# A change to a kernel

A Trainium2 kernel in raw Bass. Each change is traced through the code before it is run; then its result is given, and at the end why.

## The inputs

From the reference program:

~~~python
kernel_name = 'mk_recurrent_d2_jaxref_r8_cbd5b3'
~~~

The reference program's inputs, by name, type and shape:

~~~text
L0_attn_hidden_states: float32 [2, 1024, 128]
L0_attn_Wq: float32 [128, 128]
L0_attn_bq: float32 [128]
L0_attn_Wk: float32 [128, 128]
L0_attn_bk: float32 [128]
L0_attn_Wv: float32 [128, 128]
L0_attn_bv: float32 [128]
L0_attn_Wo: float32 [128, 128]
L0_attn_bo: float32 [128]
L0_attn_rel_emb: float32 [257, 8]
L0_attn_M: float32 [16, 8, 8]
L0_attn_z: float32 [16, 8]
L0_attn_gate_alpha: float32 []
L0_ffn_gate_w: float32 [32, 128]
L0_ffn_gate_bias: float32 [32]
L0_ffn_w_gate: float32 [32, 64, 128]
L0_ffn_w_up: float32 [32, 64, 128]
L0_ffn_w_down: float32 [32, 128, 64]
L0_ffn_sh_gate: float32 [128, 128]
L0_ffn_sh_up: float32 [128, 128]
L0_ffn_sh_down: float32 [128, 128]
L1_attn_Wqkv: float32 [128, 384]
L1_attn_Wproj: float32 [128, 128]
L1_attn_lambda_q1: float32 [64]
L1_attn_lambda_k1: float32 [64]
L1_attn_lambda_q2: float32 [64]
L1_attn_lambda_k2: float32 [64]
L1_ffn_Wqkv: float32 [6, 128, 3072]
L1_ffn_q_scale: float32 [6, 64]
L1_ffn_k_scale: float32 [6, 64]
L1_ffn_Wo: float32 [6, 1024, 128]
L1_ffn_ln_g: float32 [6, 128]
L1_ffn_ln_b: float32 [6, 128]
L1_ffn_W1: float32 [6, 128, 682]
L1_ffn_b1: float32 [6, 682]
L1_ffn_W2: float32 [6, 341, 128]
L1_ffn_b2: float32 [6, 128]
~~~

## The kernel

This version passes the check below. Parts that the changes do not touch are left out, as marked.

~~~python
from contextlib import ExitStack
import concourse.bass as bass
from concourse import mybir
F32 = mybir.dt.float32
BF16 = mybir.dt.bfloat16
ALU = mybir.AluOpType
ACT = mybir.ActivationFunctionType
AX = mybir.AxisListType
P = 128
B, S, D = 2, 1024, 128
T = B * S
NT = T // P
CH = 512
# ... lines 14 to 17 left out
HD = 8
# ... lines 19 to 52 left out
    def ps(self, name, shape, dt=F32):
# ... lines 54 to 65 left out
        ps = st.ps("turned", [P, 8, CH])
# ... lines 67 to 127 left out
def stage_project0(nc, d, xnT, qT, vaug, relmax):
    with Stage(nc, "proj0") as st:
# ... lines 130 to 135 left out
        ones = st.sb("ones", [P, S], BF16)
        ps = st.ps("qkv", [P, 8, CH])
# ... lines 138 to 142 left out
        def _(sp):
# ... lines 144 to 149 left out
            for v in range(3):
                sp.dma_start(d["kp"][v, 0:B * H0, KROWS, :], ones[0:B * H0, :]).then_inc(stored, 16)
                sp.dma_start(d["kp"][v, B * H0:, :, :].rearrange("h r s -> (h r) s"),
                             ones[0:2 * (KROWS + 1), :]).then_inc(stored, 16)
# ... lines 154 to 189 left out
        def _(dve):
            link = Chain(dve, chain)
            dve.memset(ones[:], 1.0).then_inc(ones_ready, 1)
# ... lines 193 to 216 left out
def stage_max0(nc, d, ident, qT, relmax):
    NH = B * H0
    with Stage(nc, "max0") as st:
# ... lines 220 to 226 left out
        ps = st.ps("scores", [P, 4, 2 * CH])
        loaded = [st.sem("loaded0"), st.sem("loaded1")]
        zeroed, scored, maxed = st.sem("zeroed"), st.sem("scored"), st.sem("maxed")
        sel_loaded, bound_ready, rows, rows_out = (st.sem("sel_loaded"), st.sem("bound_ready"), st.sem("rows"),
# ... lines 231 to 254 left out
        def _(pe):
# ... lines 256 to 268 left out
            for u in range(ST):
                out = ps[0:NH, 0, u * P:(u + 1) * P]
                pe.matmul(out, mcol[:, u, :], ident[:], start=True, stop=False)
                for b in range(B):
                    cols = slice(b * S + u * P, b * S + (u + 1) * P)
                    pe.matmul(out, relsel[:, 0, b, :], qpos[:, cols], start=False, stop=False)
                    mm = pe.matmul(out, relsel[:, 1, b, :], qneg[:, cols], start=False, stop=(b == B - 1))
                if u % 4 == 3:
                    mm.then_inc(rows, 1)
        @block.scalar
        def _(act):
            for c in range(2):
                act.wait_ge(rows, c + 1)
# ... lines 282 to 303 left out
def stage_attend0(nc, d, vaug):
# ... lines 305 to 310 left out
    with Stage(nc, "att0") as st:
# ... lines 312 to 318 left out
        pr = st.sb("pr", [P, 4, S])
        vh = st.sb("vh", [P, 2, ST, VW])
        ob = st.sb("ob", [P, 2, CH])
        ps = st.ps("ps", [P, 8, CH])
# ... lines 323 to 367 left out
        def _(pool):
# ... lines 369 to 371 left out
            pool.memset(pr[:], 0.0)
# ... lines 373 to 380 left out
        def _(pe):
# ... lines 382 to 391 left out
            def pv(slot, m, n):
                pe.wait_ge(exp_done, n + 3)
                for J in (2 * m, 2 * m + 1):
                    for c in range(2):
                        quad = 32 * (2 * (J % 2) + c)
                        mm = pe.matmul(ps[quad:quad + VW, 6 + slot, :], vh[:, slot, J, :],
                                       pr[:, J % 4, c * CH:(c + 1) * CH], start=(m == 0), stop=(m == ST // 2 - 1),
                                       skip_group_check=True, tile_position=(0, quad))
# ... lines 400 to 435 left out
        def _(act):
# ... lines 437 to 439 left out
            with act.Fori(0, NG) as g:
# ... lines 441 to 445 left out
                with act.Fori(0, G) as h:
                    for J in range(ST):
# ... lines 448 to 450 left out
                        act.activation(pr[:, J % 4, :],
# ... lines 452 to 495 left out
def stage_combine0(nc, d, qT, sT):
    with Stage(nc, "comb0") as st:
# ... lines 498 to 503 left out
        ps = st.ps("ps", [P, 8, CH])
        weights, sums, chain = st.sem("weights"), st.sem("sums"), st.sem("chain")
# ... lines 506 to 510 left out
        def _(sp):
            for dst, src in ((wo, d["woT"]), (bo, d["bo"]), (mrep, d["mrep"]), (z, d["z"]), (blk, d["headblk"])):
                sp.dma_start(dst[:], src).then_inc(weights, 16)
            sp.dma_start(gate[:, 0:1], d["alpha"].partition_broadcast(P)).then_inc(weights, 16)
            for quad in range(2):
                for b in range(B):
                    rows = d["o0"][1 + b * H0:1 + (b + 1) * H0, quad, :, :]
                    sp.dma_start(num[:, quad, b * S:(b + 1) * S], rows[:, 0:HD, :]).then_inc(sums, 16)
                    sp.dma_start(den[:, quad, b * S:(b + 1) * S],
                                 rows[:, HD:HD + 1, :].broadcast_to((H0, HD, S))).then_inc(sums, 16)
        @block.scalar
        def _(act):
            act.wait_ge(weights, 16 * 6)
# ... lines 524 to 541 left out
        def _(dve):
# ... lines 543 to 545 left out
            dve.wait_ge(weights, 16 * 6)
# ... lines 547 to 579 left out
        ps = st.ps("ps", [P, CH])
# ... lines 581 to 643 left out
def stage_experts(nc, d, xnT, sT, xT):
    NP = E_ // 2
    with Stage(nc, "moe") as st:
# ... lines 647 to 650 left out
        ps = st.ps("ps", [P, 4, CH])
# ... lines 652 to 681 left out
        def _(pe):
# ... lines 683 to 688 left out
            def down(slot, c, k, first=False):
                pe.wait_ge(h_scaled, k + 1)
                pe.matmul(acc[:, c, :], w[:, slot, 2, :], h[:, c % 2, :], start=first, stop=False,
                          skip_group_check=True).then_inc(down_done, 1)
# ... lines 693 to 735 left out
        def _(dve):
# ... lines 737 to 749 left out
            for c in range(NC):
                cols = slice(c * CH, (c + 1) * CH)
# ... lines 752 to 773 left out
def stage_masks(nc, d, ident, identb, negmask):
    with Stage(nc, "masks") as st:
        m = st.sb("m", [P, 2, P])
        ones = st.sb("ones", [P, S], BF16)
# ... lines 778 to 780 left out
        def _(sp):
            sp.dma_start(m[:], d["negmask"]).then_inc(loaded, 16)
            sp.wait_ge(ready, 1)
            sp.dma_start(d["ones1"], ones[0:1, :]).then_inc(stored, 16)
            for h in range(2):
                sp.dma_start(d["k1"][:, :, B * NK1 + h, :].rearrange("v e s -> (v e) s"), ones[0:3 * HD, :]
                             ).then_inc(stored, 16)
            for h in range(2 * QPK):
                sp.dma_start(d["q1"][:, :, B * NQ1 + h, :].rearrange("v e s -> (v e) s"), ones[0:3 * HD, :]
# ... lines 790 to 792 left out
        def _(dve):
            dve.memset(ones[:], 1.0).then_inc(ready, 1)
# ... lines 795 to 797 left out
def stage_project1(nc, d, xnT, vaug):
    with Stage(nc, "proj1") as st:
# ... lines 800 to 803 left out
        ps = st.ps("ps", [P, 6, CH])
# ... lines 805 to 860 left out
        def _(act):
# ... lines 862 to 865 left out
            for j, rows in enumerate((P, P, NV)):
                for c in range(NC):
                    act.wait_ge(mm_done, k + 1)
                    act.copy(r0[0:rows, j, c * CH:(c + 1) * CH], ps[0:rows, k % 6, :]).then_inc(mm_used, 1)
# ... lines 870 to 878 left out
        def _(dve):
            link = Chain(dve, chain)
            dve.memset(vaug[:], 1.0).then_inc(ones_ready, 1)
            for j, rows in enumerate((P, P, NV)):
                dve.wait_ge(mm_used, NC * (j + 1))
                split_parts(link, dve, r0[0:rows, j, :], parts[0:rows, j, 0, :], parts[0:rows, j, 1, :],
                            parts[0:rows, j, 2, :], r1[0:rows, :], r2[0:rows, :])
                dve.sem_inc(split_done, 1)
NLOADS = 3 + 4
def load_packed(eng, dst, src, parts, signal):
    blk = n = 0
    while blk < NPACK:
# ... lines 891 to 893 left out
        rows = dst[blk * HD:end * HD]
        eng.dma_start(rows, src[parts[blk]:parts[blk] + end - blk]).then_inc(signal, 16)
# ... lines 896 to 901 left out
PRU = 8
OROW = QPK
# ... lines 904 to 933 left out
def max_steps():
    full = [("full", p, u) for u in range(4, ST) for p in range(PAIRS)]
    diag = [("diag", None, i) for i in range(4)]
    rest = [("ones", None, 0)] + [("twos", None, u) for u in (2, 6)] + [("threes", p, u) for u in (3, 7)
# ... lines 938 to 949 left out
def stage_attention1(nc, d, vaug, ident, identb, negmask):
    NKH = B * NK1
    NB = KROWS + 1
    with Stage(nc, "attn1") as st:
# ... lines 954 to 960 left out
        pr = st.sb("pr", [P, PRU, 2, CH])
        vh = st.sb("vh", [P, 2, ST, VW])
        ob = st.sb("ob", [P, 2, CH])
        ps = st.ps("ps", [P, 8, CH])
# ... lines 965 to 975 left out
        halves = (slice(0, 64), slice(64, 128))
# ... lines 977 to 1025 left out
        def _(pool):
# ... lines 1027 to 1038 left out
            pool.memset(pr[:], 0.0)
# ... lines 1040 to 1059 left out
        def _(pe):
# ... lines 1061 to 1070 left out
            def max_step(kv, slot, i, first=False):
# ... lines 1072 to 1088 left out
                for half in range(2):
                    bank = ps[:, MAXB + (pos + half) % RING, :]
                    rows = halves[half]
                    if kind != "diag":
                        claim(kv, pos + half, first)
                    queries = lambda p, u: qt[rows, slot, p, place(u), :]
                    keys = lambda lo, hi: kh[rows, slot, lo * P:hi * P]
                    if kind == "diag":
                        for b in range(4):
                            mm = pe.matmul(bank[:, b * P:(b + 1) * P], queries(b // 2, 2 * u + b % 2),
                                           keys(2 * u + b % 2, 2 * u + b % 2 + 1), start=False, stop=True,
                                           skip_group_check=True)
                    elif kind == "full":
                        mm = pe.matmul(bank, queries(p, u), keys(0, 4), start=True, stop=True)
                    elif kind == "ones":
# ... lines 1104 to 1114 left out
            def qk(kv, slot, a):
# ... lines 1116 to 1120 left out
                for J, c, at in hidden_parts(a):
                    for e in range(2):
                        pe.matmul(ps[:, 2 * (a % 2) + e, at:at + P], identb[:], negmask[:, 0, :], start=first, stop=True,
                                  skip_group_check=True)
                    first = False
                for J, c, at in PAIR_UNITS[a % 11]:
                    tiles = later_tiles(J, c)
                    for e in range(2):
                        rows = halves[e]
                        mm = pe.matmul(ps[:, 2 * (a % 2) + e, at:at + tiles * P], kh[rows, slot, J * P:(J + 1) * P],
                                       qt[rows, slot, p, 4 * c + 4 - tiles:4 * c + 4, :].rearrange("p u k -> p (u k)"),
                                       start=first, stop=True, skip_group_check=True)
                mm.then_inc(qk_done, 1)
            def pv(kv, slot, g):
# ... lines 1135 to 1140 left out
                for i in PV_UNITS[g % PIECES]:
                    unit = (UNITS * slot + 11 * (g // PIECES) + i) % PRU
                    for J, c, at in PAIR_UNITS[i]:
                        tiles = later_tiles(J, c)
                        for e in range(2):
                            quad = 32 * (2 * e + c)
                            mm = pe.matmul(ps[quad:quad + VW, OUT, (4 - tiles) * P:CH], vh[:, slot % 2, J, :],
                                           pr[:, unit, e, at:at + tiles * P], start=(J == 0), stop=(J == ST - 2 + c),
                                           skip_group_check=True, tile_position=(0, quad))
# ... lines 1150 to 1178 left out
        def _(act):
# ... lines 1180 to 1191 left out
            with act.Fori(0, NKH // 4) as i:
                for s in range(4):
                    kv = 4 * i + s
                    for a in range(UNITS):
                        J, c, at = PAIR_UNITS[a % 11][-1]
                        width = at + later_tiles(J, c) * P
# ... lines 1198 to 1201 left out
                        act.activation(pr[:, (UNITS * s + a) % PRU, :, 0:width],
                                       ps[:, 2 * (a % 2):2 * (a % 2) + 2, 0:width], ACT.Exp, scale=SCALE
# ... lines 1204 to 1212 left out
        def _(dve):
            def reduce_step(kv, slot, i):
# ... lines 1215 to 1217 left out
                for half in range(2):
                    pos = STEP_POS[i] + half
                    bank = ps[:, MAXB + pos % RING, :]
                    heads = slice(2 * half, 2 * half + 2)
# ... lines 1222 to 1227 left out
                    elif kind == "ones":
# ... lines 1229 to 1261 left out
def stage_combine1(nc, d, sT):
    with Stage(nc, "comb1") as st:
# ... lines 1264 to 1268 left out
        ps = st.ps("ps", [P, 4, CH])
        ps2 = st.ps("ps2", [P, 4, CH])
        weights, chain, mixed, y_done, y_copied = (st.sem("weights"), st.sem("chain"), st.sem("mixed"),
# ... lines 1272 to 1276 left out
        def _(sp):
            sp.dma_start(wp[:], d["wproj"]).then_inc(weights, 16)
            for j in range(4):
                sp.dma_start(lam[:, j, :], d["lam"][j].partition_broadcast(P)).then_inc(weights, 16)
            for j in range(2):
                for b in range(B):
                    rows = d["o1"][OROW + b * NQ1:OROW + (b + 1) * NQ1].rearrange("(n j) r s -> j n r s", j=2)[j]
                    sp.dma_start(num[j][:, b * S:(b + 1) * S], rows[:, 0:HD, :]).then_inc(sums[j], 16)
                    sp.dma_start(den[j][:, b * S:(b + 1) * S],
                                 rows[:, HD:HD + 1, :].broadcast_to((NQ1 // 2, HD, S))).then_inc(sums[j], 16)
# ... lines 1287 to 1294 left out
        def _(pe):
            pe.wait_ge(weights, 16 * 5)
            pe.wait_ge(mixed, 4)
            for b in range(B):
                for t in range(ST):
                    rows = num[1][:, b * S + t * P:b * S + (t + 1) * P]
                    mm = pe.matmul(ps[:, 2 * b + t // 4, (t % 4) * P:(t % 4 + 1) * P], rows, wp[:],
# ... lines 1302 to 1310 left out
        def _(dve):
            link = Chain(dve, chain)
            dve.wait_ge(weights, 16 * 5)
# ... lines 1314 to 1334 left out
                                ).then_inc(y_copied, 1)
DEPTH = 6
DH = 64
WIN = 32
GI = 341
GT = (P, P, GI - 2 * P)
QK_SCALE = 8.0
HH = 8
HC = HH * DH
NPAIR = HH // 2
QT = 96
NQT = 11
NTT = S // P
XW = WIN + S + WIN
OUTS = 6
C_G, C_B, C_B2, C_A, C_GATE, NCOL = 0, 1, 2, 3, 6, 9
PROJ_AT = {1: 3, 2: 4, 3: 5, 5: 6, 6: 7}
PROJ_NEXT_AT = {8: 0, 9: 1, 10: 2}
TURN_AT = {0: 1, 1: 2, 3: 3, 4: 4, 5: 5, 7: 6, 8: 7}
TURN_NEXT_AT = {10: 0}
OUT_AT = {3: 0, 5: 1, 7: 2, 9: 3}
def out_width(e):
    return 2 * QT if e < OUTS - 1 else S - (NQT - 1) * QT
def value_parts(t):
    parts = []
    for q in range(NQT):
        lo, hi = max(q * QT - WIN, t * P), min(q * QT + QT, (t + 1) * P)
        if hi > lo:
            parts.append((q, lo - t * P, lo - (q * QT - WIN), hi - lo))
    return parts
def tiled_count(n, t):
    each = sum(len(value_parts(u)) for u in range(t % 2, NTT, 2))
    return each * n + sum(len(value_parts(u)) for u in range(t % 2, t + 1, 2))
def tile_width(t):
    return min(QT, S - t * QT)
def stage_transformer(nc, d, ident, identb, yT):
    with Stage(nc, "tr") as st:
        xs = st.sb("xs", [P, B, XW])
        w = st.sb("w", [P, 2, 3 * HC + NPAIR * P])
        w1 = st.sb("w1", [P, 2 * GI])
        w2 = st.sb("w2", [P, 3, P])
        cols_all = st.sb("cols_all", [P, DEPTH, NCOL])
        col = st.sb("col", [P, NCOL])
        rope = st.sb("rope", [P, 4, NTT, DH])
        scales = st.sb("scales", [P, DEPTH, 4, DH])
        tab = st.sb("tab", [P, 4, NTT, DH])
        mean = st.sb("mean", [P, P])
        ones = st.sb("ones", [P, DH])
        eps = st.sb("eps", [P, 1])
        ln256 = st.sb("ln256", [P, 1])
        floor = st.sb("floor", [P, 2])
        band32 = st.sb("band32", [P, 2, NPAIR * QT])
        band = st.sb("band", [P, 2, NPAIR * QT], BF16)
        sq = st.sb("sq", [P, 2, HC])
        t12 = st.sb("t12", [P, 2, 2, 2, HC])
        ss = st.sb("ss", [P, 2, 2 * HH])
        rn = st.sb("rn", [P, 2, 2 * HH])
        nq = st.sb("nq", [P, 2, 2, HC])
        qT = st.sb("qT", [P, NPAIR, S])
        kT = st.sb("kT", [P, NPAIR, XW])
        va = st.sb("va", [P, 2, HC])
        v = st.sb("v", [P, NQT, HC])
        pr = st.sb("pr", [P, 2, 2, NPAIR * QT])
        rd = st.sb("rd", [P, NPAIR * QT])
        o = st.sb("o", [P, NPAIR, 4 * QT])
        xf = st.sb("xf", [P, 2, CH])
        xc = st.sb("xc", [P, 2, CH])
        sqf = st.sb("sqf", [P, 2, CH])
        rstd = st.sb("rstd", [P, 2, CH])
        xn = st.sb("xn", [P, 2, CH])
        gl = st.sb("gl", [P, 3, CH])
        hid = st.sb("hid", [P, 3, CH])
        ps = st.ps("ps", [P, 8, CH])
        S_ = st.sem
        loaded_const, const_ready, chain = S_("loaded_const"), S_("const_ready"), S_("chain")
        w_loaded = [S_("w_loaded0"), S_("w_loaded1")]
        ffn_loaded, xs_ready, tab_ready = S_("ffn_loaded"), S_("xs_ready"), S_("tab_ready")
        projected, sq_done, rope_done = S_("projected"), S_("sq_done"), S_("rope_done")
        ss_ready, rn_over, rn_log, rn_ready = S_("ss_ready"), S_("rn_over"), S_("rn_log"), S_("rn_ready")
        summed, nq_ready, turned, qk_ready = S_("summed"), S_("nq_ready"), S_("turned"), S_("qk_ready")
# ... lines 1415 to 1422 stand in the diff
        scaled, normed = S_("scaled"), S_("normed")
        up_done, gelu_done, h_ready = S_("up_done"), S_("gelu_done"), S_("h_ready")
# ... lines 1425 to 1430 stand in the diff
        def layers(eng, run):
            run(0, 0, 0, first=True)
            with eng.Fori(0, DEPTH - 1) as L:
                for j in (1, 2, 3):
                    run(4 * L + j, L, j)
                run(4 * L + 4, L + 1, 0)
            for j in (1, 2, 3):
                run(4 * (DEPTH - 1) + j, DEPTH - 1, j, last=(j == 3))
        @block.sync
        def _(sp):
            sp.dma_start(rope[:], d["rope"]).then_inc(loaded_const, 16)
            sp.dma_start(scales[:].rearrange("p l k e -> p (l k e)"),
                         d["qk_scales"].partition_broadcast(P)).then_inc(loaded_const, 16)
            sp.dma_start(cols_all[:], d["col"].rearrange("l p a -> p l a")).then_inc(loaded_const, 16)
            sp.dma_start(band32[:], d["band"]).then_inc(loaded_const, 16)
            def load_half(L, h):
                sp.dma_start(w[:, h, :], d["w_half"][bass.ds(2 * L + h, 1)].rearrange("o p a -> (o p) a")
                             ).then_inc(w_loaded[h], 16)
            def load_ffn(L):
                sp.dma_start(w1[:], d["w1"][bass.ds(L, 1)].rearrange("o p a -> (o p) a")).then_inc(ffn_loaded, 16)
                sp.dma_start(w2[:], d["w2"][bass.ds(L, 1)].rearrange("o p a b -> (o p) a b")
                             ).then_inc(ffn_loaded, 16)
            def tile_values(n, t):
                sp.wait_ge(v_copied, NTT * n + t + 1)
                for q, src, dst, rows in value_parts(t):
                    sp.dma_start(v[dst:dst + rows, q, :], va[src:src + rows, t % 2, :]).then_inc(v_tiled[t % 2], 16)
            def run(n, L, j, first=False, last=False):
                if first:
                    for t in range(3):
                        tile_values(0, t)
                for s in range(NQT):
                    if s == 2 and ((j == 2 and not (isinstance(L, int) and L == DEPTH - 1)) or (j == 0 and not first)):
                        sp.wait_ge(out_done, OUTS * n)
                        load_half(L + 1 if j == 2 else L, 0 if j == 2 else 1)
                    if s == 6 and j == 0 and not first:
                        sp.wait_ge(down_done, 4 * L)
                        load_ffn(L)
                    if s in PROJ_AT:
                        tile_values(n, PROJ_AT[s])
                    if s in PROJ_NEXT_AT and not last:
                        tile_values(n + 1, PROJ_NEXT_AT[s])
            load_half(0, 0)
            load_half(0, 1)
            load_ffn(0)
            sp.wait_ge(const_ready, 2)
            layers(sp, run)
            for t in (NTT - 2, NTT - 1):
                sp.wait_ge(v_tiled[t % 2], 16 * tiled_count(4 * DEPTH - 1, t))
            for h in range(2):
                sp.wait_ge(w_loaded[h], 16 * DEPTH)
            sp.wait_ge(ffn_loaded, 32 * DEPTH)
        @block.tensor
        def _(pe):
            free = [None, None]
            def take(x):
                if free[x] is not None:
                    at_least(pe, *free[x])
            def scores(n, s):
                width = tile_width(s)
                at_least(pe, exp_done, NQT * n + s)
                tile = (QT * s + width - 1) // P
                pe.wait_ge(qk_ready, 2 * (NTT * n + tile) + 2)
                for e in range(2):
                    pe.matmul(ps[:, SC0 + e, 0:NPAIR * QT], identb[:], band[:, 1 if s == 0 else 0, :], start=True,
                              stop=True)
                for p in range(NPAIR):
                    for e in range(2):
                        rows = slice(e * DH, (e + 1) * DH)
                        mm = pe.matmul(ps[:, SC0 + e, p * QT:p * QT + width], kT[rows, p, s * QT:s * QT + P],
                                       qT[rows, p, s * QT:s * QT + width], start=False, stop=True,
                                       skip_group_check=True)
                mm.then_inc(scores_done, 1)
            def project(n, L, j, t):
                h, b = j // 2, j % 2
                g = NTT * n + t
                if t == 0 and b == 0:
                    pe.wait_ge(w_loaded[h], 16 * L + 16)
                if h == 0 and t % 4 == 0:
                    pe.wait_ge(xs_ready, 4 * L + 2 * b + t // 4 + 1)
                for i in range(2):
                    at_least(pe, rope_done, 2 * g - 1 + i)
                    pe.matmul(ps[:, PQ + i, :], xs[:, b, WIN + t * P:WIN + (t + 1) * P],
                              w[:, h, i * HC:(i + 1) * HC], start=True, stop=True).then_inc(projected, 1)
            def values(n, j, t):
                h, b = j // 2, j % 2
                g = NTT * n + t
                take(0)
                pe.matmul(ps[:, X0, :], xs[:, b, WIN + t * P:WIN + (t + 1) * P], w[:, h, 2 * HC:3 * HC], start=True,
                          stop=True).then_inc(v_done, 1)
                free[0] = (v_copied, g + 1)
            def weigh(n, j, s):
                a = NQT * n + s
                width = tile_width(s)
# ... lines 1524 to 1533 stand in the diff
                for p in range(NPAIR):
                    for e in range(2):
                        head = 2 * p + e
                        mm = pe.matmul(ps[e * DH:(e + 1) * DH, NUM, p * QT:p * QT + width],
                                       v[:, s, head * DH:(head + 1) * DH], pr[:, slot, e, p * QT:p * QT + width],
                                       start=True, stop=True, tile_position=(0, e * DH), skip_group_check=True)
                mm.then_inc(num_done, 1)
            def turn(n, t):
                g = NTT * n + t
                for i, x in ((0, 1), (1, 0)):
                    take(x)
                    pe.wait_ge(nq_ready, 2 * g + 1 + i)
                    for p in range(NPAIR):
                        mm = pe.transpose(ps[:, X0 + x, p * P:(p + 1) * P], nq[:, t % 2, i, p * P:(p + 1) * P], ident[:])
                    mm.then_inc(turned, 1)
                    free[x] = (qk_ready, 2 * g + 1 + i)
            def project_out(n, h, e):
                width = out_width(e)
                slot = 2 * (e % 2) * QT
                take(1)
                pe.wait_ge(o_ready, NQT * n + min(2 * e + 2, NQT))
                for p in range(NPAIR):
                    mm = pe.matmul(ps[:, X1, 0:width], w[:, h, 3 * HC + p * P:3 * HC + (p + 1) * P],
                                   o[:, p, slot:slot + width], start=(p == 0), stop=(p == NPAIR - 1))
                mm.then_inc(out_done, 1)
                free[1] = (x_added, OUTS * n + e + 1)
            def mean_of(k, c):
                take(0)
                pe.wait_ge(xf_ready, k + 1)
                pe.matmul(ps[:, X0, :], mean[:], xf[:, c, :], start=True, stop=True).then_inc(mean_done, 1)
                free[0] = (centered, k + 1)
            def variance(k, c):
                take(0)
                pe.wait_ge(squared, k + 1)
                pe.matmul(ps[:, X0, :], mean[:], sqf[:, c, :], start=True, stop=True).then_inc(var_done, 1)
                free[0] = (rstd_log, k + 1)
            def up(k, c, L, rotated):
                pe.wait_ge(normed, k + 1)
                pe.wait_ge(ffn_loaded, 32 * L + 32)
                for t in range(3):
                    if t == 1:
                        pe.wait_ge(rope_done, 2 * rotated)
                    else:
                        take(0)
                        take(1)
                    rows, lo, bank = GT[t], t * P, (X0, PQ, X0)[t]
                    for half in range(2):
                        mm = pe.matmul(ps[0:rows, bank + half, :], w1[:, half * GI + lo:half * GI + lo + rows],
                                       xn[:, c, :], start=True, stop=True)
                    mm.then_inc(up_done, 1)
                    if t != 1:
                        free[0] = free[1] = (h_ready, 3 * k + t + 1)
            def down(k):
                take(0)
                pe.wait_ge(h_ready, 3 * k + 3)
                for t in range(3):
                    mm = pe.matmul(ps[:, X0, :], w2[0:GT[t], t, :], hid[0:GT[t], t, :], start=(t == 0), stop=(t == 2))
                mm.then_inc(down_done, 1)
                free[0] = (fed, k + 1)
            def feed_step(s, L, f, rotated):
                k = 2 * f
                if s == 0:
                    up(k, 0, L, rotated)
                elif s == 1:
                    down(k)
                elif s == 2:
                    mean_of(k + 1, 1)
                elif s == 3:
                    variance(k + 1, 1)
                elif s == 4:
                    up(k + 1, 1, L, rotated)
                elif s == 5:
                    down(k + 1)
            def run(n, L, j, first=False, last=False):
                h, b = j // 2, j % 2
                feeding = (j == 3 or j == 0) and not first
                if first:
                    for t in range(3):
                        project(0, 0, 0, t)
                        values(0, 0, t)
                    turn(0, 0)
                free[0] = (qk_ready, 2) if first else (v_copied, NTT * n + 3)
                free[1] = (qk_ready, 2 * NTT * n + 1)
                for s in range(NQT):
                    scores(n, s)
                    if s:
                        weigh(n, j, s - 1)
                    elif not first:
                        weigh(n - 1, j - 1, NQT - 1)
                    if s in TURN_AT:
                        turn(n, TURN_AT[s])
                    if s in TURN_NEXT_AT and not last:
                        turn(n + 1, TURN_NEXT_AT[s])
                    if s in PROJ_AT:
                        if feeding and s in (1, 5):
                            f = 2 * L if j == 3 else 2 * L - 1
                            pe.wait_ge(h_ready, 3 * (2 * f + s // 4) + 2)
                        project(n, L, j, PROJ_AT[s])
                        values(n, j, PROJ_AT[s])
                    if s in PROJ_NEXT_AT and not last:
                        project(n + 1, L if j < 3 else L + 1, (j + 1) % 4, PROJ_NEXT_AT[s])
                        values(n + 1, (j + 1) % 4, PROJ_NEXT_AT[s])
                    if s in OUT_AT:
                        project_out(n, h, OUT_AT[s])
                    if s < 2 and not first:
                        project_out(n - 1, ((j - 1) % 4) // 2, OUTS - 2 + s)
                    if feeding:
                        feed_step(s, L if j == 3 else L - 1, 2 * L if j == 3 else 2 * L - 1,
                                  NTT * n + (3 if s == 0 else 6))
                    if h == 1 and s == 8:
                        mean_of(2 * (2 * L + b), 0)
                    if h == 1 and s == 9:
                        variance(2 * (2 * L + b), 0)
            pe.wait_ge(const_ready, 2)
            layers(pe, run)
            n = 4 * DEPTH
            weigh(n - 1, 3, NQT - 1)
            for s in range(6):
                if s < 2:
                    project_out(n - 1, 1, OUTS - 2 + s)
                feed_step(s, DEPTH - 1, 2 * DEPTH - 1, NTT * n)
        @block.scalar
        def _(act):
            def exps(n, j, s):
                act.wait_ge(scores_done, NQT * n + s + 1)
                act.activation(pr[:, (j + s) % 2, :, :], ps[:, SC0:SC0 + 2, 0:NPAIR * QT], ACT.Exp,
                               scale=QK_SCALE).then_inc(exp_done, 1)
            def squares(n, t):
                g = NTT * n + t
                for i in range(2):
                    act.wait_ge(projected, 2 * g + 1 + i)
                    at_least(act, ss_ready, 2 * g - 1 + i)
                    act.activation(sq[:, i, :], ps[:, PQ + i, :], ACT.Square).then_inc(sq_done, 1)
            def copy_v(n, t):
                act.wait_ge(v_done, NTT * n + t + 1)
                if t > 1:
                    act.wait_ge(v_tiled[t % 2], 16 * tiled_count(n, t - 2))
                else:
                    at_least(act, v_tiled[t % 2], 16 * tiled_count(n - 1, NTT - 2 + t))
# ... lines 1673 to 1680 stand in the diff
                g = NTT * n + t
                act.wait_ge(ss_ready, 2 * g + 2)
                act.activation(rn[:, t % 2, :], ss[:, t % 2, :], ACT.Relu, bias=floor[:, 0:1]).then_inc(rn_over, 1)
                act.wait_ge(rn_over, g + 1)
                act.activation(rn[:, t % 2, :], rn[:, t % 2, :], ACT.Ln, bias=floor[:, 1:2],
                               scale=2.0 ** 16).then_inc(rn_log, 1)
                act.wait_ge(rn_log, g + 1)
                act.activation(rn[:, t % 2, :], rn[:, t % 2, :], ACT.Exp, scale=-0.5,
                               bias=ln256[:, 0:1]).then_inc(rn_ready, 1)
            def copy_turned(n, t):
                g = NTT * n + t
                act.wait_ge(turned, 2 * g + 1)
                act.copy(qT[:, :, t * P:(t + 1) * P], ps[:, X1, :].rearrange("p (a c) -> p a c", c=P)
                         ).then_inc(qk_ready, 1)
                act.wait_ge(turned, 2 * g + 2)
                act.copy(kT[:, :, WIN + t * P:WIN + (t + 1) * P], ps[:, X0, :].rearrange("p (a c) -> p a c", c=P)
                         ).then_inc(qk_ready, 1)
            def center_squares(k, c):
                act.wait_ge(centered, k + 1)
                act.activation(sqf[:, c, :], xc[:, c, :], ACT.Square).then_inc(squared, 1)
            def deviations(k, c):
                act.wait_ge(var_done, k + 1)
                act.activation(rstd[:, c, :], ps[:, X0, :], ACT.Ln, bias=eps[:, 0:1]).then_inc(rstd_log, 1)
                act.wait_ge(rstd_log, k + 1)
                act.activation(rstd[:, c, :], rstd[:, c, :], ACT.Exp, scale=-0.5).then_inc(rstd_done, 1)
            def gelus(k):
                for t in range(3):
                    act.wait_ge(up_done, 3 * k + t + 1)
                    rows, bank = GT[t], (X1, PK, X1)[t]
                    act.activation(gl[0:rows, t, :], ps[0:rows, bank, :], ACT.Gelu,
                                   bias=col[0:rows, C_GATE + t:C_GATE + t + 1]).then_inc(gelu_done, 1)
                act.preload_act_table_set("natural_log_exp_and_others")
            def feed_step(s, f):
                k = 2 * f
                if s == 0:
                    gelus(k)
                elif s == 2:
                    center_squares(k + 1, 1)
                elif s == 3:
                    deviations(k + 1, 1)
                elif s == 4:
                    gelus(k + 1)
            def run(n, L, j, first=False, last=False):
                h, b = j // 2, j % 2
                feeding = (j == 3 or j == 0) and not first
                if first:
                    for t in range(3):
                        squares(0, t)
                        copy_v(0, t)
                        if t < 2:
                            roots(0, t)
                    copy_turned(0, 0)
                for s in range(NQT):
                    exps(n, j, s)
                    if s:
                        invert(n, s - 1)
                    elif not first:
                        invert(n - 1, NQT - 1)
                    if s - 1 in PROJ_AT:
                        roots(n, PROJ_AT[s - 1])
                    if s - 1 in PROJ_NEXT_AT and not last:
                        roots(n + 1, PROJ_NEXT_AT[s - 1])
                    if s == 0:
                        roots(n, 2)
                    if s in TURN_AT:
                        copy_turned(n, TURN_AT[s])
                    if s in TURN_NEXT_AT and not last:
                        copy_turned(n + 1, TURN_NEXT_AT[s])
                    if s in PROJ_AT:
                        squares(n, PROJ_AT[s])
                        copy_v(n, PROJ_AT[s])
                    if s in PROJ_NEXT_AT and not last:
                        squares(n + 1, PROJ_NEXT_AT[s])
                        copy_v(n + 1, PROJ_NEXT_AT[s])
                    if feeding:
                        feed_step(s, 2 * L if j == 3 else 2 * L - 1)
                    if h == 1 and s == 8:
                        center_squares(2 * (2 * L + b), 0)
                    if h == 1 and s == 9:
                        deviations(2 * (2 * L + b), 0)
            act.preload_act_table_set("natural_log_exp_and_others")
            act.wait_ge(const_ready, 2)
            layers(act, run)
            invert(4 * DEPTH - 1, NQT - 1)
            for s in range(6):
                feed_step(s, 2 * DEPTH - 1)
        @block.vector
        def _(dve):
            link = Chain(dve, chain)
            def rotate(n, t):
                g = NTT * n + t
                slot = t % 2
                for i in range(2):
                    dve.wait_ge(sq_done, 2 * g + 1 + i)
                    at_least(dve, nq_ready, 2 * g - 2)
                    product = ps[:, PQ + i, :].rearrange("p (h z e) -> p h z e", z=2, e=DH // 2)
                    table = [tab[:, 2 * i + k, t, :].rearrange("p (z e) -> p z e", z=2).unsqueeze(1).broadcast_to(
                        (P, HH, 2, DH // 2)) for k in range(2)]
                    out = [t12[:, slot, i, k, :].rearrange("p (h z e) -> p h z e", z=2, e=DH // 2) for k in range(2)]
                    dve.tensor_tensor(out[0], product, table[0], ALU.mult)
                    dve.tensor_tensor(out[1], product[:, :, ::-1, :], table[1], ALU.mult).then_inc(rope_done, 1)
                    dve.tensor_reduce(ss[:, slot, i * HH:(i + 1) * HH], sq[:, i, :].rearrange("p (h e) -> p h e", e=DH),
                                      AX.X, ALU.add).then_inc(ss_ready, 1)
            def outputs(n, s):
                a = NQT * n + s
# ... lines 1786 to 1794 stand in the diff
                dve.wait_ge(out_done, OUTS * n + e + 1)
                at_least(dve, x_added, OUTS * n + e)
                dve.tensor_tensor(yT[:, lo:lo + width], yT[:, lo:lo + width], ps[:, X1, 0:width],
                                  ALU.add).then_inc(x_added, 1)
            def shifted(dst, b, c, signal):
                lo = c * CH
                src = yT[:, b * S:(b + 1) * S]
                dve.tensor_copy(dst[0:DH, 0:CH], src[0:DH, lo:lo + CH])
                skip = 1 if c == 0 else 0
                dve.tensor_copy(dst[DH:P, skip:CH], src[DH:P, lo - 1 + skip:lo + CH - 1]).then_inc(signal, 1)
            def shift_feed(n, b, c):
                dve.wait_ge(x_added, OUTS * n + (3 if c == 0 else OUTS))
                shifted(xf[:, c, :], b, c, xf_ready)
            def center(k, c):
                dve.wait_ge(mean_done, k + 1)
                dve.wait_ge(xf_ready, k + 1)
                dve.tensor_tensor(xc[:, c, :], xf[:, c, :], ps[:, X0, :], ALU.subtract).then_inc(centered, 1)
            def normalize(k, c):
                dve.wait_ge(rstd_done, k + 1)
                dve.wait_ge(centered, k + 1)
                dve.tensor_tensor(xn[:, c, :], xc[:, c, :], rstd[:, c, :], ALU.mult).then_inc(scaled, 1)
                dve.wait_ge(scaled, k + 1)
                dve.tensor_scalar(xn[:, c, :], xn[:, c, :], col[:, C_G:C_G + 1], col[:, C_B:C_B + 1], ALU.mult,
                                  ALU.add).then_inc(normed, 1)
            def gate(k):
                for t in range(3):
                    rows, bank = GT[t], (X0, PQ, X0)[t]
                    dve.wait_ge(gelu_done, 3 * k + t + 1)
                    dve.scalar_tensor_tensor(hid[0:rows, t, :], ps[0:rows, bank, :], col[0:rows, C_A + t:C_A + t + 1],
                                             gl[0:rows, t, :], ALU.add, ALU.mult).then_inc(h_ready, 1)
            def feed(k, b, c):
                lo = b * S + c * CH
                dve.wait_ge(down_done, k + 1)
                dve.wait_ge(xf_ready, k + 2 - c)
                dve.scalar_tensor_tensor(yT[:, lo:lo + CH], ps[:, X0, :], col[:, C_B2:C_B2 + 1], yT[:, lo:lo + CH],
                                         ALU.add, ALU.add).then_inc(fed, 1)
            def shift_next(k, b, c):
                dve.wait_ge(fed, k + 1)
                shifted(xs[:, b, WIN + c * CH:WIN + (c + 1) * CH], b, c, xs_ready)
            def scale_tables(L):
                for k in range(4):
                    ins = dve.tensor_tensor(tab[:, k, :, :], rope[:, k, :, :],
                                            scales[:, bass.ds(L, 1), k, :].broadcast_to((P, NTT, DH)), ALU.mult)
                ins.then_inc(tab_ready, 1)
                dve.wait_ge(tab_ready, L + 1)
            def feed_step(s, n, f, b):
                k = 2 * f
                if s == 0:
                    gate(k)
                elif s == 1:
                    shift_feed(n - 1, b, 1)
                    feed(k, b, 0)
                elif s == 2:
                    center(k + 1, 1)
                    shift_next(k, b, 0)
                elif s == 3:
                    normalize(k + 1, 1)
                elif s == 4:
                    gate(k + 1)
                elif s == 5:
                    feed(k + 1, b, 1)
                    shift_next(k + 1, b, 1)
            def run(n, L, j, first=False, last=False):
                h, b = j // 2, j % 2
                feeding = (j == 3 or j == 0) and not first
                if first:
                    for t in range(3):
                        rotate(0, t)
                for s in range(NQT):
                    if s:
                        outputs(n, s - 1)
                    elif not first:
                        outputs(n - 1, NQT - 1)
                    if s in PROJ_AT:
                        rotate(n, PROJ_AT[s])
                    if s in PROJ_NEXT_AT and not last:
                        rotate(n + 1, PROJ_NEXT_AT[s])
                    if s in OUT_AT:
                        add_out(n, b, OUT_AT[s])
                    if s < 2 and not first:
# ... lines 1875 to 1893 left out
            dve.memset(ones[:], 1.0)
# ... lines 1895 to 1900 left out
            for b in range(B):
                for c in range(2):
                    shifted(xs[:, b, WIN + c * CH:WIN + (c + 1) * CH], b, c, xs_ready)
# ... lines 1904 to 1915 left out
        def _(pool):
            def combine(g, slot):
# ... lines 1918 to 1923 left out
                for i in range(2):
                    pool.wait_ge(summed, 2 * g + 1 + i)
                    pool.tensor_tensor(nq[:, slot, i, :].rearrange("p (h e) -> p h e", e=DH),
                                       t12[:, slot, i, 0, :].rearrange("p (h e) -> p h e", e=DH),
                                       rn[:, slot, i * HH:(i + 1) * HH].unsqueeze(2).broadcast_to((P, HH, DH)),
# ... lines 1929 to 1991 left out
def stage_final(nc, d, ident, yT):
    with Stage(nc, "final") as st:
# ... lines 1994 to 1997 left out
        ps = st.ps("ps", [P, 4, CH])
# ... lines 1999 to 2002 left out
        def _(act):
            for c in range(NC):
                cols = slice(c * CH, (c + 1) * CH)
# ... lines 2006 to 2010 left out
        def _(dve):
            link = Chain(dve, chain)
            dve.wait_ge(back, 32)
            for c in range(NC):
                cols = slice(c * CH, (c + 1) * CH)
# ... lines 2016 to 2035 left out
def host_arrays(inputs):
# ... lines 2037 to 2053 left out
    a["headblk"] = np.kron(np.eye(H0, dtype=np.float32), np.ones((HD, HD), np.float32))
# ... lines 2055 to 2068 left out
    half = np.arange(0, DH, 2, dtype=np.float32)
    pos = np.arange(S, dtype=np.float32)
    freqs = pos[:, None] * (np.float32(1.0) / np.float32(10000.0) ** (half / np.float32(DH)))[None, :]
    freqs = np.concatenate([freqs, freqs], -1)
    base = (half + np.float32(0.4 * DH)) / np.float32(1.4 * DH)
    scale = base[None, :] ** ((pos - S // 2) / np.float32(WIN // 2))[:, None]
    scale = np.concatenate([scale, scale], -1)
    sign = np.where(np.arange(DH) < DH // 2, np.float32(-1), np.float32(1))
    cos, sin = np.cos(freqs), np.sin(freqs) * sign
    tables = np.stack([cos * scale, sin * scale, cos * (1 / scale), sin * (1 / scale)]).astype(np.float32)
    a["rope"] = c(tables.reshape(4, NTT, P, DH).transpose(2, 0, 1, 3))
    other = (np.arange(DH) + DH // 2) % DH
    qs, ks = g["L1_ffn_q_scale"], g["L1_ffn_k_scale"]
    a["qk_scales"] = c(np.stack([qs, qs[:, other], ks, ks[:, other]], axis=1).reshape(-1))
    behind = np.arange(P)[:, None] - np.arange(QT)[None, :]
    seen = (behind >= 0) & (behind <= WIN)
    seen = np.stack([seen, seen & (np.arange(P)[:, None] >= WIN)], axis=1)
    a["band"] = c(np.tile(np.where(seen, np.float32(0), np.float32(-1e30)), (1, 1, NPAIR)))
    wqkv = g["L1_ffn_Wqkv"].reshape(DEPTH, P, 3, 2, HC).transpose(0, 3, 1, 2, 4).reshape(2 * DEPTH, P, 3 * HC)
    wo = g["L1_ffn_Wo"].reshape(2 * DEPTH, NPAIR, P, P).transpose(0, 2, 1, 3).reshape(2 * DEPTH, P, NPAIR * P)
# ... lines 2089 to 2129 left out
~~~

## The check

Each version is built for the chip and then run in the instruction-level simulator with its race detector on. The run must end, and the outputs must be finite and agree with the reference within bounds. A version can fail by a data race, a semaphore race, a deadlock, NaN or inf, wrong values, a read of memory that it has not written, or a refusal by the build. The simulator fills memory that was never written with NaN and refuses most reads of bytes that still belong to an earlier tile.

## Change 1, to the kernel above

~~~diff
--- before.py
+++ after.py
@@ -1415,8 +1415,7 @@
         scores_done, exp_done = S_("scores_done"), S_("exp_done")
         v_done, v_copied = S_("v_done"), S_("v_copied")
         v_tiled = [S_("v_tiled0"), S_("v_tiled1")]
-        den_done, num_done, rd_log, rd_ready, o_ready = (S_("den_done"), S_("num_done"), S_("rd_log"),
-                                                         S_("rd_ready"), S_("o_ready"))
+        num_done, rd_log, rd_ready, o_ready = S_("num_done"), S_("rd_log"), S_("rd_ready"), S_("o_ready")
         out_done, x_added = S_("out_done"), S_("x_added")
         xf_ready, mean_done, centered, squared = S_("xf_ready"), S_("mean_done"), S_("centered"), S_("squared")
         var_done, rstd_log, rstd_done = S_("var_done"), S_("rstd_log"), S_("rstd_done")
@@ -1425,6 +1424,8 @@
         down_done, fed, col_ready = S_("down_done"), S_("fed"), S_("col_ready")
         block = st.block()
         SC0, SC1, NUM, DEN, PQ, PK, X0, X1 = range(8)
+        THIRD = NPAIR * WIN
+        dens = ps[:].rearrange("p a b -> p (a b)")[:, DEN * CH - THIRD:DEN * CH + 2 * THIRD]
         def at_least(eng, sem, value):
             if not (isinstance(value, int) and value <= 0):
                 eng.wait_ge(sem, value)
@@ -1524,10 +1525,12 @@
                 slot = (j + s) % 2
                 pe.wait_ge(exp_done, a + 1)
                 at_least(pe, o_ready, a)
-                for e in range(2):
-                    mm = pe.matmul(ps[e * DH:(e + 1) * DH, DEN, 0:NPAIR * QT], ones[:], pr[:, slot, e, :], start=True,
-                                   stop=True, tile_position=(0, e * DH), skip_group_check=True)
-                mm.then_inc(den_done, 1)
+                for third, rows in ((1, slice(0, P)), (0, slice(0, 2 * WIN)), (2, slice(P - 2 * WIN, P))):
+                    for e in range(2):
+                        weights = pr[rows, slot, e, :].rearrange("p (a c) -> p a c", c=QT)
+                        pe.matmul(dens[e * DH:(e + 1) * DH, (2 - third) * THIRD:(3 - third) * THIRD], ones[rows, :],
+                                  weights[:, :, third * WIN:(third + 1) * WIN], start=True, stop=True,
+                                  tile_position=(rows.start, e * DH), skip_group_check=True)
                 t = (QT * s + width - 1) // P
                 for u in range(max(t - 1, 0), t + 1):
                     pe.wait_ge(v_tiled[u % 2], 16 * tiled_count(n, u))
@@ -1673,8 +1676,8 @@
                 act.copy(va[:, t % 2, :], ps[:, X0, :]).then_inc(v_copied, 1)
             def invert(n, s):
                 a = NQT * n + s
-                act.wait_ge(den_done, a + 1)
-                act.activation(rd[:], ps[:, DEN, 0:NPAIR * QT], ACT.Ln).then_inc(rd_log, 1)
+                act.wait_ge(num_done, a + 1)
+                act.activation(rd[:], dens, ACT.Ln).then_inc(rd_log, 1)
                 act.wait_ge(rd_log, a + 1)
                 act.activation(rd[:], rd[:], ACT.Exp, scale=-1.0).then_inc(rd_ready, 1)
             def roots(n, t):
@@ -1786,9 +1789,10 @@
                 width = tile_width(s)
                 dve.wait_ge(num_done, a + 1)
                 dve.wait_ge(rd_ready, a + 1)
-                dve.tensor_tensor(o[:, :, (s % 4) * QT:(s % 4) * QT + width],
-                                  ps[:, NUM, 0:NPAIR * QT].rearrange("p (a c) -> p a c", c=QT)[:, :, 0:width],
-                                  rd[:].rearrange("p (a c) -> p a c", c=QT)[:, :, 0:width],
+                thirds = width // WIN
+                dve.tensor_tensor(o[:, :, (s % 4) * QT:(s % 4) * QT + width].rearrange("p a (t c) -> p a t c", c=WIN),
+                                  ps[:, NUM, 0:NPAIR * QT].rearrange("p (a t c) -> p a t c", t=3, c=WIN)[:, :, 0:thirds, :],
+                                  rd[:].rearrange("p (t a c) -> p a t c", t=3, c=WIN)[:, :, ::-1, :][:, :, 0:thirds, :],
                                   ALU.mult).then_inc(o_ready, 1)
             def add_out(n, b, e):
                 lo, width = b * S + 2 * e * QT, out_width(e)
~~~

### Trace

1. The hunks, in order.
   - Hunk 1 drops the semaphore `den_done`; the other four names stay.
   - Hunk 2 adds `THIRD = NPAIR * WIN` and `dens`, a flat PSUM view around the border of banks NUM and DEN.
   - Hunk 3 replaces two denominator matmuls over 384 columns by six over 128 columns, some with 64 contraction rows, with tile positions, and no increment.
   - Hunk 4 makes `invert` wait on `num_done` and read `dens`.
   - Hunk 5 makes `outputs` read NUM and `rd` as 4-axis views, with the thirds of `rd` reversed.

2. Addresses of `dens`. `NPAIR` is 4, so `THIRD` is 128. `SC0, SC1, NUM, DEN, ... = range(8)` gives NUM = 2 and DEN = 3. The slice is 1536-128 = 1408 up to 1536+256 = 1792, that is bank 2 columns 384..511 and bank 3 columns 0..255. Does this overlap the numerators? They write `p * QT:p * QT + width` in bank 2, at most 3*96+96 = 384 columns. The ranges only touch at 384, so no byte is shared.

3. Which part goes where.
   - third 1 writes `dens[:, 128:256]`, bank 3 columns 0..127, with all rows.
   - third 0 writes 256:384, bank 3 columns 128..255, with rows 0..63.
   - third 2 writes 0:128, bank 2 columns 384..511, with rows 64..127.

   Each output lies in one bank and has 128 columns, matching 4*32 weights. All three parts are written for both e, hence all 128 partitions and all 384 columns.

4. Are 64 rows enough for the sum? `behind` is row minus column, visible for 0..32. Columns 0..31 see rows 0..63; columns 64..95 see rows 64..127; columns 32..63 see rows 32..95 and get all rows. The other rows hold exp(8 * -1e30) = 0. The first tile uses band index 1, which only removes rows below 32; column 0 still sees row 32. The sums are unchanged and nonzero.

5. Last tile, s = 10: width is min(96, 1024-960) = 64. Columns 64..95 of each pair get no score matmul, but the identity matmul over `0:NPAIR * QT` writes the band there, and `exps` writes `pr` whole. Those columns sum to 33 ones. `Ln` therefore sees finite positive values in all of `dens`.

6. Operand legality of the matmuls. `ones[rows, :]` is [64 or 128, 64]; `ones` is `[P, DH]` and `dve.memset(ones[:], 1.0)` fills it before use. Weights and moving rows start at 0 or 64, the output at 0 or 64, and `tile_position=(rows.start, e * DH)` agrees, as the Trainium skill's TensorE page demands. The moving operand is [rows, 4, 32], two element steps, against a flat 128-column output. The chip takes such strides; whether the builder insists on equal axis counts is not decided by a printed line. The sizes agree, so this remains a small doubt, not a finding.

7. Can two row tiles write one bank together? Third 0 (rows 0..63) writes bank 3 and third 2 (rows 64..127) writes bank 2, so the two disjoint row tiles are in different banks. Third 1 before third 0 for the same e shares array rows 0..63 and columns, so they cannot be disjoint tiles. Third 2 and the following numerators share bank 2: for equal e they share array cells, and for different e the outputs are partitions 0..63 against 64..127, different quadrants. The PSUM page reports the measured collision per bank and 32-partition quadrant. The suspicion closes on that.

8. Written bits. Every matmul here has `start=True, stop=True`. A numerator's start clears the bits of bank 2 over its quadrants, including the third 2 columns, but the PSUM page says bits are cleared, not data. No matmul adds to these columns later, so the sums survive until read.

9. The removed increment. `invert` waits `num_done >= a + 1`, raised by the last numerator matmul, issued after the six denominators. The TensorE page states that MATMULs complete in program order, so this covers the denominators. It also keeps the ScalarE read of bank 2 away from the numerator writes, which `den_done` would not have done.

10. The reuse side. Does PE overwrite banks 2 or 3 while they are read? weigh for a+1 first does `at_least(pe, o_ready, a)` with its own index, needing outputs(a) finished. outputs(a) waits `rd_ready >= a + 1`, raised by the second activation after `act.wait_ge(rd_log, a + 1)`. So the `Ln` read and the DVE read both precede PE. The two readers of bank 2 are also ordered: DVE starts after `rd_ready`, and the next `Ln` needs the next `num_done`, which needs this `o_ready`. The same chain protects `rd` against overwriting.

11. Does the later wait close a cycle? Between denominators and numerators PE waits `v_tiled`, which needs ScalarE's `copy_v` and SP's DMA. At iteration s, ScalarE runs `invert(n, s - 1)` before that iteration's copy.
    - s = 1: weigh(0) needs tile 0, copied in the prologue or at the previous round's s = 8.
    - s = 5: weigh(4) has t = 479//128 = 3, copied at s = 1.
    - s = 6: tile 4, copied at s = 2.
    - s = 7: tile 5, copied at s = 3.
    - s = 9: t = 863//128 = 6, copied at s = 5.
    - s = 10 and the next s = 0: tile 7, copied at s = 6.

    Every copy is earlier on ScalarE.

12. SP could be held before a tile DMA. At s = 2 it waits `out_done >= OUTS * n`, met by PE's `project_out` at s = 0 and 1, which need only weigh up to index 0. That tile was moved earlier. At s = 6 it waits `down_done >= 4 * L`, met by feed step 5; PE's weigh there needs tile 3, moved by SP at s = 1. The tail runs weigh, then `invert(4 * DEPTH - 1, NQT - 1)`, with tile 7 present. No cycle is found.

13. `pr` reuse. `exps` at s writes slot (j+s)%2 after `scores_done`, whose matmuls follow weigh(s-2) on PE. With in-order completion the six new reads are finished by then.

14. The multiplication in `outputs`. `rd` is stored as third 2, 1, 0, each (a, c). The view "(t a c) -> p a t c" with `::-1` gives t = 0, 1, 2 as thirds 0, 1, 2. NUM "(a t c)" splits each 96 into three 32s, and `o` likewise. With width 64, `thirds` is 2: reversed indices 2 and 1 give thirds 0 and 1. Shapes are [128,4,3,32], or [128,4,2,32] at the end. Each operand has three element dims after the partition, which fits the three 3-D patterns of the Trainium skill's DVE page. Only one tensor input is PSUM.

15. `act.activation(rd[:], dens, ...)` reads 384 contiguous columns over two banks. The advanced-details page allows a single instruction to read several PSUM banks, and `exps` reads two already. `den_done` has no remaining use in the printed lines.

16. Weighing: no fault appears in layout, ordering or progress. The riskiest new access is ScalarE's read of bank 2, now shared with numerators; it is closed by `act.wait_ge(num_done, a + 1)` in front and PE's `at_least(pe, o_ready, a)` behind. What remains is the builder's view of the 3-axis moving operand. The forecast is a pass.

Verdict before the run: it passes the check (chance of passing: 86 in 100).

### Result

The version passed the check. It also gave the right result on a Trainium2 chip.

## Why change 1 passed

A near version failed with a data race:

~~~text
PsumBankConflict: PSUM bank conflict (core 0): Activation READ(tr_ps) and the earlier PE WRITE(tr_ps) both use PSUM bank 2, partitions 0-31, and nothing orders them: the earlier instruction is PE instruction #7737 and engine Activation is only synchronized with PE instructions through #7730.
Prior Instruction I-8479 :  PE Matmult out=[dt.float32@tr_ps_set+1312:[[4096, 64], [1, 96]]] in=[dt.float32@tr_pr_set+288:[[1536, 128], [1, 96]], dt.float32@tr_v_set+384:[[5632, 128], [1, 64]]] start_tensor_calc=True stop_tensor_calc=True tile_size=(128, 64) tile_position=(0, 0) 
[cut]
~~~

From that version to this one:

~~~diff
--- before.py
+++ after.py
@@ -1416,6 +1416,5 @@
         v_done, v_copied = S_("v_done"), S_("v_copied")
         v_tiled = [S_("v_tiled0"), S_("v_tiled1")]
-        den_done, num_done, rd_log, rd_ready, o_ready = (S_("den_done"), S_("num_done"), S_("rd_log"),
-                                                         S_("rd_ready"), S_("o_ready"))
+        num_done, rd_log, rd_ready, o_ready = S_("num_done"), S_("rd_log"), S_("rd_ready"), S_("o_ready")
         out_done, x_added = S_("out_done"), S_("x_added")
         xf_ready, mean_done, centered, squared = S_("xf_ready"), S_("mean_done"), S_("centered"), S_("squared")
@@ -1527,11 +1526,10 @@
                 pe.wait_ge(exp_done, a + 1)
                 at_least(pe, o_ready, a)
-                for third, rows in ((0, slice(0, 2 * WIN)), (2, slice(P - 2 * WIN, P)), (1, slice(0, P))):
+                for third, rows in ((1, slice(0, P)), (0, slice(0, 2 * WIN)), (2, slice(P - 2 * WIN, P))):
                     for e in range(2):
                         weights = pr[rows, slot, e, :].rearrange("p (a c) -> p a c", c=QT)
-                        mm = pe.matmul(dens[e * DH:(e + 1) * DH, (2 - third) * THIRD:(3 - third) * THIRD], ones[rows, :],
-                                       weights[:, :, third * WIN:(third + 1) * WIN], start=True, stop=True,
-                                       tile_position=(rows.start, e * DH), skip_group_check=True)
-                mm.then_inc(den_done, 1)
+                        pe.matmul(dens[e * DH:(e + 1) * DH, (2 - third) * THIRD:(3 - third) * THIRD], ones[rows, :],
+                                  weights[:, :, third * WIN:(third + 1) * WIN], start=True, stop=True,
+                                  tile_position=(rows.start, e * DH), skip_group_check=True)
                 t = (QT * s + width - 1) // P
                 for u in range(max(t - 1, 0), t + 1):
@@ -1679,5 +1677,5 @@
             def invert(n, s):
                 a = NQT * n + s
-                act.wait_ge(den_done, a + 1)
+                act.wait_ge(num_done, a + 1)
                 act.activation(rd[:], dens, ACT.Ln).then_inc(rd_log, 1)
                 act.wait_ge(rd_log, a + 1)
~~~

The change places a third of the denominators in bank 2 (NUM), columns 384..511, because `dens` starts at `DEN * CH - THIRD` = 1408. The numerator matmuls write columns 0..383 of that bank, so no byte is shared, but ScalarE's `Ln` over `dens` now reads a bank that PE is still writing unless it waits for the numerators.

`act.wait_ge(num_done, a + 1)` keeps this right. The increment sits on the last numerator matmul, issued after the six denominator matmuls, and the Trainium skill's TensorE page has MATMULs complete in program order. Behind the read, `at_least(pe, o_ready, a)` holds PE's next tile.

The near version waited on `den_done`, raised by the last denominator matmul. Its message names a ScalarE read and an earlier PE write with `[1, 96]` columns and `tr_v_set` as an operand, both in bank 2, partitions 0-31: a numerator matmul, PE instruction #7737, with ScalarE synchronized only through #7730. The rule, two engines on one bank and quadrant need an order even at disjoint columns, is in the message and the PSUM page.

The near version also issued thirds in the order 0, 2, 1; the message does not concern that order.

The trace in hindsight. The forecast was right. Step 9 decided it: it says the wait on `num_done` keeps the bank 2 read away from the numerator writes, "which `den_done` would not have done"; the near run shows that. Step 13 stands: scores(s) follows weigh(s-2) on PE, and weigh(s-2) is the last earlier reader of that `pr` slot. The result settles step 6's doubt: the three-axis moving operand is accepted and right on the chip. Step 12's progress argument holds in the run. Step 6 had left the builder's view open; step 7's row-tile order was not isolated by any run.

To carry over. When a PSUM region is moved into spare columns of a bank that another group writes, check that its reader is ordered, in front or behind, against every access by another engine to that whole bank and quadrant, not just to its own bytes.
